# A change to a kernel

A Trainium2 kernel in Tile for eight cores. Each change is traced through the code before it is run; then its result is given, and at the end why.

## The inputs

From the reference program:

~~~python
kernel_name = 'mk_decoder_postln_d1_seqx_r8_80e7e4'
~~~

The reference program's inputs, by name, type and shape, before any split over the cores:

~~~text
x: bfloat16 [4, 256, 512]
ctx_4096: bfloat16 [4, 1601, 512]
L0_attn_w_qkv: bfloat16 [512, 6144]
L0_attn_w_o: bfloat16 [4096, 512]
L0_xattn_Wq: bfloat16 [1536, 512]
L0_xattn_Wk: bfloat16 [384, 512]
L0_xattn_Wv: bfloat16 [384, 512]
L0_xattn_Wo: bfloat16 [512, 1536]
L0_ffn_lora_A: bfloat16 [8, 16, 512]
L0_ffn_lora_B: bfloat16 [8, 512, 16]
L0_ffn_W: bfloat16 [512, 512]
L0_ffn_bias: bfloat16 [512]
L0_ffn_lora_weights: bfloat16 [8]
~~~

## The kernel

This version passes the check below.

~~~python
import numpy as np
import ml_dtypes
from concourse import mybir, bass
from concourse.libnrt import PhysicalAddress, logical_to_physical_core_id, get_dma_mask_from_physical
BF = mybir.dt.bfloat16
F32 = mybir.dt.float32
AF = mybir.ActivationFunctionType
OP = mybir.AluOpType
AX = mybir.AxisListType
POOL = mybir.EngineType.Pool
PAIR = ("core_a", "core_b")
GROUPS = [list(range(8))]
EPS = 1e-5
SHIFT = 20.0
def input_shard_spec():
    return {
        "x": (PAIR, None, None),
        "ctx_4096": (PAIR, None, None),
        "L0_attn_w_o": ("hbm", None),
        "L0_xattn_Wq": ("hbm", None),
        "L0_xattn_Wk": ("hbm", None),
        "L0_xattn_Wv": ("hbm", None),
        "L0_xattn_Wo": (None, "hbm"),
    }
def _bf(a):
    return np.ascontiguousarray(a).astype(ml_dtypes.bfloat16)
def _tables():
    i = np.arange(128)
    eye = np.eye(128)
    mask = np.where(i[None, :] <= i[:, None], 0.0, -30000.0)
    tri = np.where(i[:, None] <= i[None, :], 1.0, 0.0)
    maskT = np.where(i[:, None] <= i[None, :], 0.0, -30000.0)
    cst = np.concatenate([eye, tri, maskT, -eye, mask], axis=1)
    inv = 1.0 / 10000.0 ** (np.arange(0, 128, 2, dtype=np.float32) / 128)
    fr = np.arange(256, dtype=np.float32)[None, :] * np.concatenate([inv, inv])[:, None]
    trig = _bf(np.concatenate([np.cos(fr), np.where(i[:, None] < 64, 1.0, -1.0) * np.sin(fr)], axis=1))
    return _bf(cst), trig
def kernel(tc, ins, outs):
    nc = tc.nc
    out = outs[0]
    cst_np, trig_np = _tables()
    cst_d = nc.inline_tensor(cst_np, name="cst_tab")
    trig_d = nc.inline_tensor(trig_np, name="trig_tab")
    TE, V, S, G, SP = nc.tensor, nc.vector, nc.scalar, nc.gpsimd, nc.sync
    with (
        tc.sbuf_pool(name="cs", bufs=1) as cs,
        tc.sbuf_pool(name="wk", bufs=3) as wk,
        tc.psum_pool(name="pa", bufs=2) as pa,
        tc.psum_pool(name="pb", bufs=2) as pb,
        tc.psum_pool(name="pc", bufs=2) as pc,
    ):
        def bank(shape=(128, 512), dt=F32):
            return pb.tile(list(shape), dt, name="bank", tag="bank")
        def aux(shape=(128, 512), dt=F32):
            return pc.tile(list(shape), dt, name="aux", tag="aux")
        def wide():
            return pa.tile([128, 2, 512], F32, name="wide", tag="wide")
        recv1 = cs.tile([128, 2, 512], BF, name="recv1")
        recv2 = cs.tile([128, 514], BF, name="recv2")
        fin = cs.tile([128, 8, 512], BF, name="fin")
        primed = cs.tile([128, 4], BF, name="primed")
        MANUAL = {mybir.EngineType.PE, mybir.EngineType.Activation, mybir.EngineType.DVE, mybir.EngineType.Pool}
        order = tc.manual_schedule(engines=MANUAL)
        order.__enter__()
        xs = cs.tile([128, 2, 512], BF, name="xs")
        SP.dma_start(out=xs[:], in_=ins["x"][0].rearrange("(t p) d -> p t d", p=128))
        cst = cs.tile([128, 640], BF, name="cst")
        idt = cs.tile([128, 128], BF, name="idt")
        S.dma_start(out=idt[:], in_=cst_d[:, 0:128])
        ident = idt[:]
        tri, maskT, negid, mask = (cst[:, i * 128:(i + 1) * 128] for i in range(1, 5))
        trig = cs.tile([128, 512], BF, name="trig")
        S.dma_start(out=trig[:], in_=trig_d[:, :])
        S.dma_start(out=cst[:, 128:384], in_=cst_d[:, 128:384])
        pid = SP.partition_id()
        hf = pid % 2
        act_pid = S.partition_id()
        slot_of = [(act_pid + 1) % 2, act_pid % 2]
        warm = cs.tile([128, 512], BF, name="warm")
        V.memset(warm[:], 0.0)
        epst = cs.tile([128, 1], F32, name="epst")
        V.memset(epst[:], EPS)
        S.preload_act_table_set("natural_log_exp_and_others")
        wp = bank()
        for i in range(6):
            TE.matmul(wp[:], lhsT=warm[:, 0:128], rhs=warm[:], start=True, stop=True)
        wqkv = ins["L0_attn_w_qkv"].rearrange("(k p) c -> p k c", p=128)
        wk_s = cs.tile([128, 4, 512], BF, name="wk_s")
        for i in range(2):
            SP.dma_start(out=wk_s[:, :, i * 256:(i + 1) * 256], in_=wqkv[:, :, bass.ds(hf * 512 + 4096 + i * 256, 256)])
        wq_s = [cs.tile([128, 4, 512], BF, name=f"wq_s{g}") for g in range(4)]
        wv_s = cs.tile([128, 4, 512], BF, name="wv_s")
        for i in range(2):
            SP.dma_start(out=wq_s[0][:, :, i * 256:(i + 1) * 256], in_=wqkv[:, :, bass.ds(hf * 2048 + i * 256, 256)])
        SP.dma_start(out=wv_s[:], in_=wqkv[:, :, bass.ds(hf * 512 + 5120, 512)])
        for g in range(1, 4):
            SP.dma_start(out=wq_s[g][:], in_=wqkv[:, :, bass.ds(hf * 2048 + g * 512, 512)])
        wo_s = cs.tile([128, 16, 512], BF, name="wo_s")
        wo_v = ins["L0_attn_w_o"].rearrange("(h p) c -> p h c", p=128)
        for g in range(2):
            SP.dma_start(out=wo_s[:, 8 * g:8 * g + 8, :], in_=wo_v[:, 8 * g:8 * g + 8, :])
        ctx = ins["ctx_4096"]
        wkT = cs.tile([128, 4, 192], BF, name="wkT")
        wvT = cs.tile([128, 4, 192], BF, name="wvT")
        wqT = cs.tile([128, 4, 768], BF, name="wqT")
        woT = cs.tile([128, 6, 512], BF, name="woT")
        SP.dma_start_transpose(out=wkT[:], in_=ins["L0_xattn_Wk"][:, :])
        SP.dma_start_transpose(out=wvT[:], in_=ins["L0_xattn_Wv"][:, :])
        ctxTl = cs.tile([128, 4, 16], BF, name="ctxTl")
        SP.dma_start_transpose(out=ctxTl[:], in_=ctx[0, 1585:1601])
        for c0, c1 in ((0, 512), (512, 1024), (1024, 1600)):
            t = cs.tile([128, 4, c1 - c0], BF, name=f"ctx_{c0}")
            SP.dma_start_transpose(out=t[:], in_=ctx[0, c0:c1])
            if c0 == 0:
                cparts = []
            cparts.append((c0, c1, t))
        SP.dma_start_transpose(out=wqT[:], in_=ins["L0_xattn_Wq"][:, :])
        SP.dma_start_transpose(out=woT[:], in_=ins["L0_xattn_Wo"][:, :])
        SP.dma_start(out=cst[:, 384:640], in_=cst_d[:, 384:640])
        xp = cs.tile([128, 2, 512], BF, name="xp")
        xtiles = ins["x"][0].rearrange("(t p) d -> t p d", p=128)
        SP.dma_start(out=xp[:, 1], in_=xtiles[bass.ds(hf, 1)].rearrange("t p d -> p (t d)"))
        SP.dma_start(out=xp[:, 0], in_=xtiles[bass.ds((pid + 1) % 2, 1)].rearrange("t p d -> p (t d)"))
        wf = cs.tile([128, 4, 512], BF, name="wf")
        SP.dma_start_transpose(out=wf[:], in_=ins["L0_ffn_W"][:, :])
        la = cs.tile([128, 512], BF, name="la")
        SP.dma_start(out=la[:], in_=ins["L0_ffn_lora_A"].rearrange("n r d -> (n r) d"))
        lb = cs.tile([128, 4, 8, 16], BF, name="lb")
        lbv = ins["L0_ffn_lora_B"].rearrange("n (t p) r -> t p n r", p=128)
        for t in range(4):
            SP.dma_start(out=lb[:, t], in_=lbv[t])
        bias = cs.tile([1, 512], BF, name="bias")
        SP.dma_start(out=bias[:], in_=ins["L0_ffn_bias"][None, :])
        lwt = cs.tile([1, 8], BF, name="lwt")
        SP.dma_start(out=lwt[:], in_=ins["L0_ffn_lora_weights"][None, :])
        ones = cs.tile([1, 128], BF, name="ones")
        V.memset(ones[:], 1.0)
        KT = cs.tile([97, 2, 1920], BF, name="KT")
        G.memset(KT[0:96, :, 1601:1664], 0.0)
        G.memset(KT[96:97], 1.0)
        VX = cs.tile([128, 15, 2, 97], BF, name="VX")
        G.memset(VX[:, :, :, 96:97], 1.0)
        xT = cs.tile([128, 4, 256], BF, name="xT")
        p = aux((128, 4, 256), BF)
        for k in range(4):
            for t in range(2):
                TE.transpose(p[:, k, t * 128:(t + 1) * 128], xs[:, t, k * 128:(k + 1) * 128], ident)
        for i in range(3):
            TE.matmul(wp[:], lhsT=warm[:, 0:128], rhs=warm[:], start=True, stop=True)
        V.tensor_copy(xT[:, 0:2, :], p[:, 0:2, :])
        S.copy(xT[:, 2:4, :], p[:, 2:4, :])
        cosb = trig[:, 0:256][:, None, :].to_broadcast([128, 2, 256])
        sinb = trig[:, 256:512][:, None, :].to_broadcast([128, 2, 256])
        maskTb = maskT[:, None, :].to_broadcast([128, 2, 128])
        trib = tri[:, None, None, :].to_broadcast([128, 2, 2, 128])
        kr = cs.tile([128, 4, 256], BF, name="kr")
        qr = cs.tile([128, 16, 256], BF, name="qr")
        vs = cs.tile([128, 2, 4, 129], BF, name="vs")
        G.memset(vs[:, :, :, 128:129], 1.0)
        yT = cs.tile([128, 16, 2, 128], BF, name="yT")
        rcs = cs.tile([128, 16, 2], F32, name="rcs")
        ascale = float(128 ** -0.5)
        live = {}
        def proj(key, w, c0):
            p = aux((128, 2, 256))
            for i in range(2):
                for k in range(4):
                    TE.matmul(p[:, i, :], lhsT=w[:, k, c0 + i * 128:c0 + (i + 1) * 128], rhs=xT[:, k, :], start=(k == 0), stop=(k == 3))
            q = wk.tile([128, 2, 256], BF, name="q_sb")
            S.copy(q[:], p[:])
            t1 = wk.tile([128, 2, 256], BF, name="t1")
            G.tensor_mul(t1[:], q[:], cosb)
            t2 = wk.tile([128, 2, 256], BF, name="t2")
            live[key] = (q, t1, t2)
        def turn(key):
            q, t1, t2 = live[key]
            V.tensor_mul(t2[0:64], q[64:128], sinb[64:128])
            V.tensor_mul(t2[64:128], q[0:64], sinb[0:64])
        def rope(key, dst):
            q, t1, t2 = live.pop(key)
            V.tensor_add(dst, t1[:], t2[:])
        def vproj(t):
            p = aux()
            for k in range(4):
                TE.matmul(p[:], lhsT=xT[:, k, t * 128:(t + 1) * 128], rhs=wv_s[:, k, :], start=(k == 0), stop=(k == 3))
            S.copy(vs[:, t, :, 0:128], p[:].rearrange("p (a d) -> p a d", a=4))
        def scores(pr_):
            h0, j = 2 * pr_, pr_ // 2
            s = wide()
            qv = qr[:, h0:h0 + 2, :].rearrange("p h (t q) -> p t h q", t=2)
            odd = pr_ % 2 == 1
            TE.matmul(s[:, 0, :], lhsT=kr[:, j, 0:128], rhs=qv, start=True, stop=not odd)
            if odd:
                TE.matmul(s[:, 0, 0:256], lhsT=ident, rhs=maskTb, start=False, stop=True)
            TE.matmul(s[:, 1, 0:256], lhsT=kr[:, j, 128:256], rhs=qr[:, h0:h0 + 2, 128:256], start=True, stop=not odd)
            if odd:
                TE.matmul(s[:, 1, 0:256], lhsT=ident, rhs=maskTb, start=False, stop=True)
            sf = s[:].rearrange("p a b -> p (a b)")
            pt = wk.tile([128, 3, 2, 128], BF, name="pt")
            S.activation(pt[:].rearrange("p a h q -> p (a h q)"), sf[:, 0:768], AF.Exp, scale=ascale)
            live["s", pr_] = pt
        def causal(pr_):
            pt = live["s", pr_]
            if pr_ % 2 == 0:
                G.tensor_mul(pt[:, 0:3:2], pt[:, 0:3:2], trib)
        def values(pr_):
            h0, j = 2 * pr_, pr_ // 2
            pt = live.pop(("s", pr_))
            yn = wk.tile([128, 2, 2, 128], BF, name="yn")
            for i in range(2):
                y = bank((128, 2, 129))
                TE.matmul(y[:, 0, :], lhsT=pt[:, 0, i, :], rhs=vs[:, 0, j, :], start=True, stop=True)
                TE.matmul(y[:, 1, :], lhsT=pt[:, 1, i, :], rhs=vs[:, 0, j, :], start=True, stop=False)
                TE.matmul(y[:, 1, :], lhsT=pt[:, 2, i, :], rhs=vs[:, 1, j, :], start=False, stop=True)
                rc = rcs[:, h0 + i, :]
                V.reciprocal(rc, y[:, :, 128])
                V.tensor_mul(yn[:, i], y[:, :, 0:128], rc[:, :, None].to_broadcast([128, 2, 128]))
            live["y", pr_] = yn
        def flip(pr_):
            yn = live.pop(("y", pr_))
            p = aux((128, 2, 2, 128), BF)
            for i in range(2):
                for t in range(2):
                    TE.transpose(p[:, i, t, :], yn[:, i, t, :], ident)
            for t in range(2):
                S.copy(yT[:, 2 * pr_:2 * pr_ + 2, bass.ds(slot_of[t], 1), :], p[:, :, t:t + 1, :])
        def exact_self():
            for pr_ in range(8):
                h0, j = 2 * pr_, pr_ // 2
                s = wide()
                for i in range(2):
                    h = h0 + i
                    TE.matmul(s[:, i, 0:128], lhsT=qr[:, h, 0:128], rhs=kr[:, j, 0:128], start=True, stop=False)
                    TE.matmul(s[:, i, 0:128], lhsT=ident, rhs=mask, start=False, stop=True)
                    TE.matmul(s[:, i, 128:384], lhsT=qr[:, h, 128:256], rhs=kr[:, j, :], start=True, stop=False)
                    TE.matmul(s[:, i, 256:384], lhsT=ident, rhs=mask, start=False, stop=True)
                mx = wk.tile([128, 2, 2], F32, name="mx")
                V.reduce_max(mx[:, 0, :], s[:, :, 0:128], axis=AX.X)
                V.reduce_max(mx[:, 1, :], s[:, :, 128:384], axis=AX.X)
                nm = wk.tile([128, 2, 2], F32, name="nm")
                V.tensor_scalar(nm[:], mx[:], -ascale, None, op0=OP.mult)
                pr = wk.tile([128, 2, 384], BF, name="pr")
                sm = wk.tile([128, 2, 2], F32, name="sm")
                for i in range(2):
                    S.activation(pr[:, i, 0:128], s[:, i, 0:128], AF.Exp, bias=nm[:, 0, i:i + 1], scale=ascale, accum_out=sm[:, 0, i:i + 1])
                    S.activation(pr[:, i, 128:384], s[:, i, 128:384], AF.Exp, bias=nm[:, 1, i:i + 1], scale=ascale, accum_out=sm[:, 1, i:i + 1])
                rc = wk.tile([128, 2, 2], F32, name="rc")
                V.reciprocal(rc[:], sm[:])
                pts = wk.tile([128, 2, 384], BF, name="pts")
                for i in range(2):
                    V.tensor_scalar(pr[:, i, 0:128], pr[:, i, 0:128], rc[:, 0, i:i + 1], None, op0=OP.mult)
                    V.tensor_scalar(pr[:, i, 128:384], pr[:, i, 128:384], rc[:, 1, i:i + 1], None, op0=OP.mult)
                    q = aux((128, 3, 128), BF)
                    for c in range(3):
                        TE.transpose(q[:, c, :], pr[:, i, c * 128:(c + 1) * 128], ident)
                    V.tensor_copy(pts[:, i], q[:].rearrange("p c q -> p (c q)"))
                yp = aux((128, 2, 256))
                for i in range(2):
                    TE.matmul(yp[:, i, :], lhsT=vs[:, 0, j, 0:128], rhs=pts[:, i, 0:256], start=True, stop=False)
                    TE.matmul(yp[:, i, 128:256], lhsT=vs[:, 1, j, 0:128], rhs=pts[:, i, 256:384], start=False, stop=True)
                for t in range(2):
                    S.copy(yT[:, h0:h0 + 2, bass.ds(slot_of[t], 1), :], yp[:].rearrange("p h (t q) -> p h t q", t=2)[:, :, t:t + 1, :])
        ENG = [mybir.EngineType.PE, mybir.EngineType.Activation, mybir.EngineType.DVE, mybir.EngineType.Pool, mybir.EngineType.SP]
        def row_bad(dst, vals, n):
            g = wk.tile([128, n], F32, name="fl_g")
            V.tensor_scalar(g[:], vals, 1e-30, None, op0=OP.is_ge)
            V.scalar_tensor_tensor(g[:], vals, 1e20, g[:], op0=OP.is_le, op1=OP.mult)
            c = wk.tile([128, 1], F32, name="fl_c")
            V.reduce_sum(c[:], g[:], axis=AX.X)
            V.tensor_scalar(dst, c[:], -1.0, float(n), op0=OP.mult, op1=OP.add)
        onec = cs.tile([128, 1], BF, name="onec")
        V.memset(onec[:], 1.0)
        def k_proj(src, n, c0, kv, eng=None):
            p = aux()
            for k in range(4):
                TE.matmul(p[0:96, 0:n], lhsT=wkT[:, k, kv * 96:(kv + 1) * 96], rhs=src[:, k, :], start=(k == 0), stop=(k == 3))
            (eng or S.copy)(KT[0:96, kv, c0:c0 + n], p[0:96, 0:n])
        def v_proj(src, n, st, eng=None):
            p = aux()
            for k in range(4):
                TE.matmul(p[0:n, 0:192], lhsT=src[:, k, :], rhs=wvT[:, k, :], start=(k == 0), stop=(k == 3))
            (eng or V.tensor_copy)(VX[0:n, st, :, 0:96], p[0:n, 0:192].rearrange("p (a d) -> p a d", a=2))
        def v_proj4(src, st):
            p = wide()
            for i in range(4):
                for k in range(4):
                    TE.matmul(p[:, i // 2, (i % 2) * 192:(i % 2) * 192 + 192], lhsT=src[:, k, i * 128:(i + 1) * 128], rhs=wvT[:, k, :], start=(k == 0), stop=(k == 3))
                if i == 1:
                    yield
            S.copy(VX[:, st:st + 4, :, 0:96].rearrange("p (b i) a d -> p b (i a) d", b=2), p[:, :, 0:384].rearrange("p b (x d) -> p b x d", x=4))
            yield
        def v_pair(src, st):
            p = aux((128, 2, 192))
            for i in range(2):
                for k in range(4):
                    TE.matmul(p[:, i, :], lhsT=src[:, k, i * 128:(i + 1) * 128], rhs=wvT[:, k, :], start=(k == 0), stop=(k == 3))
            V.tensor_copy(VX[:, st:st + 2, :, 0:96], p[:].rearrange("p i (a d) -> p i a d", a=2))
        fill = []
        for c0, c1, t in cparts:
            w = min(512, c1 - c0)
            for kv in range(2):
                fill.append(lambda t=t, w=w, c0=c0, kv=kv: k_proj(t[:, :, 0:w], w, c0, kv))
        last = cs.tile([128, 4, 65], BF, name="ctx_last")
        def filler(n):
            for _ in range(n):
                if fill:
                    fill.pop(0)()
        def qproj(p):
            proj(p, wq_s[p // 2], (p % 2) * 256)
        def qd(p):
            return qr[:, 2 * p:2 * p + 2, :]
        proj("k0", wk_s, 0)
        turn("k0")
        qproj(0)
        turn(0)
        rope("k0", kr[:, 0:2, :])
        proj("k1", wk_s, 256)
        rope(0, qd(0))
        turn("k1")
        qproj(1)
        rope("k1", kr[:, 2:4, :])
        turn(1)
        vproj(0)
        vproj(1)
        rope(1, qd(1))
        qproj(2)
        turn(2)
        for p in range(8):
            scores(p)
            causal(p)
            if p + 2 < 8:
                rope(p + 2, qd(p + 2))
            if p + 3 < 8:
                qproj(p + 3)
            else:
                filler(1)
            if p >= 1:
                values(p - 1)
            if p + 3 < 8:
                turn(p + 3)
            if p >= 2:
                flip(p - 2)
        filler(1)
        values(7)
        flip(6)
        V.tensor_copy(last[:, :, 0:64], cparts[2][2][:, :, 512:576])
        V.tensor_copy(last[:, :, 64:65], ctxTl[:, :, 15:16])
        filler(1)
        with tc.collective(replica_groups=GROUPS, shared_outs=[recv1[:], recv2[:], fin[:], primed[:]], sems=8) as cc:
            def send(dst, src, sem, to_root=False):
                for arm in tc.SwitchCoreId([POOL], n=128):
                    me = arm.logical % 8
                    base = arm.logical - me
                    ps = arm.pa.phys
                    pd = logical_to_physical_core_id(base + (0 if to_root else me ^ 1), arm.node_id_4)
                    pp = PhysicalAddress.from_phys(pd)
                    cc.remote_dma(
                        dst(me), src, remote_sem=cc.sems[sem], pid=pp.pnc, routing_id=pp.rid,
                        dma_engine_mask=get_dma_mask_from_physical(ps, pd),
                    )
            def rstd(dst, var, eps, power):
                S.activation(dst, var, AF.Ln, bias=eps)
                S.activation(dst, dst, AF.Exp, scale=power)
            class LN:
                def __init__(self, z, eps=None):
                    self.z, self.eps = z, eps if eps is not None else epst
                    st = wk.tile([128, 6], F32, name="lnst")
                    V.bn_stats(st[:], z)
                    self.ag = wk.tile([128, 2], F32, name="lnag")
                    V.bn_aggr(self.ag[:], st[:])
                def scale(self):
                    self.rs = wk.tile([128, 1], F32, name="lnrs")
                    rstd(self.rs[:], self.ag[:, 1:2], self.eps[:], -0.5)
                def apply(self, dst):
                    V.tensor_scalar(dst, self.z, self.ag[:, 0:1], self.rs[:], op0=OP.subtract, op1=OP.mult)
            def layernorm(dst, z, eps=None):
                n = LN(z, eps)
                n.scale()
                n.apply(dst)
            QT = cs.tile([97, 2, 8, 128], BF, name="QT")
            G.memset(QT[96:97], -SHIFT * 96 ** 0.5)
            weT = cs.tile([128, 4, 512], BF, name="weT")
            wom = cs.tile([128, 6], F32, name="wom")
            bb = cs.tile([128, 512], BF, name="bb")
            lws = cs.tile([128, 8], F32, name="lws")
            lbs = cs.tile([128, 4, 8, 16], BF, name="lbs")
            lbT = cs.tile([128, 512], BF, name="lbT")
            def lora_scale():
                lwp = aux((128, 8))
                TE.matmul(lwp[:], lhsT=ones[:], rhs=lwt[:], start=True, stop=True)
                V.tensor_scalar(lws[:], lwp[:], 2.0, None, op0=OP.mult)
                for t in range(4):
                    G.tensor_mul(lbs[:, t], lb[:, t], lws[:, :, None].to_broadcast([128, 8, 16]))
                p = aux()
                TE.matmul(p[:], lhsT=ones[:], rhs=bias[:], start=True, stop=True)
                S.copy(bb[:], p[:])
            def lora_flip():
                p = aux((128, 512), BF)
                for t in range(4):
                    TE.transpose(p[:, t * 128:(t + 1) * 128], lbs[:, t].rearrange("p n r -> p (n r)"), ident)
                V.tensor_copy(lbT[:], p[:])
            def ffn_weight(k):
                p = aux()
                TE.matmul(p[:], lhsT=la[:, k * 128:(k + 1) * 128], rhs=lbT[:], start=True, stop=False, skip_group_check=True)
                TE.matmul(p[:, k * 128:(k + 1) * 128], lhsT=ident, rhs=ident, start=False, stop=True, skip_group_check=True)
                V.tensor_add(weT[:, k, :], wf[:, k, :], p[:])
            def ffn_all():
                for k in range(4):
                    ffn_weight(k)
            def center_wo():
                V.reduce_sum(wom[:], woT[:], axis=AX.X)
                V.tensor_scalar(wom[:], wom[:], -1.0 / 512, None, op0=OP.mult)
                for c in range(6):
                    V.tensor_scalar(woT[:, c, :], woT[:, c, :], wom[:, c:c + 1], None, op0=OP.add)
            def q_proj(h):
                p = aux((128, 2, 256))
                for i in range(2):
                    for k in range(4):
                        TE.matmul(p[0:96, i, :], lhsT=wqT[:, k, (h + i) * 96:(h + i + 1) * 96], rhs=x1T[:, k, :], start=(k == 0), stop=(k == 3))
                V.tensor_copy(QT[0:96, :, h:h + 2, :], p[0:96].rearrange("p h (t q) -> p t h q", t=2))
            def q_half(h, qt):
                p = aux((128, 2, 128))
                for i in range(2):
                    for k in range(4):
                        TE.matmul(p[0:96, i, :], lhsT=wqT[:, k, (h + i) * 96:(h + i + 1) * 96], rhs=x1T[:, k, qt * 128:(qt + 1) * 128], start=(k == 0), stop=(k == 3))
                V.tensor_copy(QT[0:96, qt, h:h + 2, :], p[0:96])
            x1 = cs.tile([128, 2, 512], BF, name="x1")
            x1T = cs.tile([128, 4, 256], BF, name="x1T")
            halfid = cs.tile([128, 128], BF, name="halfid")
            V.tensor_scalar(halfid[:], ident, 0.5, None, op0=OP.mult)
            def out_proj(z, t, h0, h1):
                for h in range(h0, h1):
                    TE.matmul(z[t][:], lhsT=yT[:, h, t, :], rhs=wo_s[:, h, :], start=(h == 0), stop=False, skip_group_check=True)
            def add_x(z, t):
                TE.matmul(z[t][:], lhsT=halfid[:], rhs=xp[:, t, :], start=False, stop=False, skip_group_check=True)
            def give(z, t, sem):
                snd1 = wk.tile([128, 512], BF, name=f"snd1_{t}", bufs=1)
                S.copy(snd1[:], z[t][:])
                send(lambda me: recv1[:, 1 - t, :], snd1[:], sem)
                cc.wait_inc(cc.sems[sem], 16, acquire=[recv1[:, 1 - t, :]])
            def take(z, t):
                TE.matmul(z[t][:], lhsT=ident, rhs=recv1[:, t, :], start=False, stop=True, skip_group_check=True)
                return LN(z[t][:])
            def flip_x1(t):
                p = aux((128, 4, 128), BF)
                for k in range(4):
                    TE.transpose(p[:, k, :], x1[:, t, k * 128:(k + 1) * 128], ident)
                V.tensor_copy(x1T[:, :, t * 128:(t + 1) * 128], p[:])
            rb = cs.tile([128, 4], BF, name="rb")
            V.memset(rb[:], 0.0)
            z1 = [bank(), bank()]
            out_proj(z1, 1, 0, 8)
            flip(7)
            out_proj(z1, 1, 8, 16)
            add_x(z1, 1)
            out_proj(z1, 0, 0, 2)
            give(z1, 1, 0)
            center_wo()
            out_proj(z1, 0, 2, 16)
            add_x(z1, 0)
            give(z1, 0, 1)
            v0 = v_proj4(cparts[0][2], 0)
            next(v0)
            n0 = take(z1, 0)
            next(v0)
            n0.scale()
            lora_scale()
            k_proj(cparts[2][2][:, :, 0:512], 512, 1024, 1)
            n0.apply(x1[:, 0, :])
            for kv in range(2):
                k_proj(last[:], 65, 1536, kv)
            flip_x1(0)
            v_proj(last[:], 65, 12, S.copy)
            v_pair(cparts[1][2][:, :, 0:256], 4)
            q_half(0, 0)
            q_half(2, 0)
            xscale = float(96 ** -0.5)
            rows = [128] * 12 + [65, 128, 128]
            groups = [(2 * g, 2 * g + 1) for g in range(7)] + [(14,)]
            OT = cs.tile([128, 2, 6, 128], BF, name="OT")
            xr = cs.tile([128, 2, 8], F32, name="xr")
            def exact_block(qt, kv):
                mx2 = wk.tile([128, 4, 4], F32, name="fx_mx", bufs=1)
                for h in range(4):
                    for c, (k0, w) in enumerate(((0, 512), (512, 512), (1024, 512))):
                        p = aux()
                        TE.matmul(p[:, 0:w], lhsT=QT[0:96, qt, 4 * kv + h, :], rhs=KT[0:96, kv, k0:k0 + w], start=True, stop=True)
                        V.reduce_max(mx2[:, h, c:c + 1], p[:, 0:w], axis=AX.X)
                    p = aux()
                    for k0, w, o in ((1536, 65, 0), (1664, 256, 65)):
                        TE.matmul(p[:, o:o + w], lhsT=QT[0:96, qt, 4 * kv + h, :], rhs=KT[0:96, kv, k0:k0 + w], start=True, stop=True)
                    V.reduce_max(mx2[:, h, 3:4], p[:, 0:321], axis=AX.X)
                m = wk.tile([128, 4], BF, name="fx_m", bufs=1)
                V.reduce_max(m[:], mx2[:], axis=AX.X)
                p = aux()
                for h in range(4):
                    TE.matmul(p[96:97, h * 128:(h + 1) * 128], lhsT=m[:, h:h + 1], rhs=negid, start=True, stop=True, tile_position=(0, 96))
                V.tensor_copy(QT[96:97, qt, 4 * kv:4 * kv + 4, :], p[96:97, :].rearrange("p (h q) -> p h q", h=4))
                acc = aux((128, 4, 97))
                for st in range(15):
                    n = rows[st]
                    p = aux()
                    TE.matmul(p[:], lhsT=KT[:, kv, st * 128:(st + 1) * 128], rhs=QT[:, qt, 4 * kv:4 * kv + 4, :], start=True, stop=True)
                    e = wk.tile([128, 4, 128], BF, name="fx_e", bufs=2)
                    S.activation(e[0:n], p[0:n, :].rearrange("p (h q) -> p h q", h=4), AF.Exp, scale=xscale)
                    for h in range(4):
                        TE.matmul(acc[:, h, :], lhsT=e[0:n, h, :], rhs=VX[0:n, st, kv, :], start=(st == 0 and h == 0), stop=(st == 14), skip_group_check=True)
                rc = wk.tile([128, 4], F32, name="fx_r", bufs=1)
                V.reciprocal(rc[:], acc[:, :, 96])
                o = wk.tile([128, 4, 96], BF, name="fx_o", bufs=1)
                V.tensor_mul(o[:], acc[:, :, 0:96], rc[:, :, None].to_broadcast([128, 4, 96]))
                of = o[:].rearrange("p h d -> p (h d)")
                p = aux((128, 3, 128), BF)
                for c in range(3):
                    TE.transpose(p[:, c, :], of[:, c * 128:(c + 1) * 128], ident)
                V.tensor_copy(OT[:, qt, 3 * kv:3 * kv + 3, :], p[:])
            class Block:
                def __init__(self, qt, kv):
                    self.qt, self.kv, self.acc, self.e = qt, kv, None, {}
                def st(self, g):
                    p = wide()
                    for i, st in enumerate(groups[g]):
                        TE.matmul(p[:, i, :], lhsT=KT[:, self.kv, st * 128:(st + 1) * 128], rhs=QT[:, self.qt, 4 * self.kv:4 * self.kv + 4, :], start=True, stop=True)
                    n = len(groups[g])
                    e = wk.tile([128, 2, 4, 128], BF, name="pexp", bufs=4)
                    S.activation(e[:, 0:n].rearrange("p a h q -> p (a h q)"), p[:, 0:n].rearrange("p a b -> p (a b)"), AF.Exp, scale=xscale)
                    self.e[g] = e
                def av(self, g):
                    if self.acc is None:
                        self.acc = bank((128, 4, 97))
                    e = self.e.pop(g)
                    for i, st in enumerate(groups[g]):
                        n = rows[st]
                        for h in range(4):
                            TE.matmul(self.acc[:, h, :], lhsT=e[0:n, i, h, :], rhs=VX[0:n, st, self.kv, :], start=(st == 0 and h == 0), stop=(st == 14), skip_group_check=True)
                def end(self, meanwhile=None):
                    rc = xr[:, self.qt, 4 * self.kv:4 * self.kv + 4]
                    V.reciprocal(rc, self.acc[:, :, 96])
                    o = wk.tile([128, 4, 96], BF, name="xo")
                    V.tensor_mul(o[:], self.acc[:, :, 0:96], rc[:, :, None].to_broadcast([128, 4, 96]))
                    of = o[:].rearrange("p h d -> p (h d)")
                    if meanwhile:
                        meanwhile()
                    p = aux((128, 3, 128), BF)
                    for c in range(3):
                        TE.transpose(p[:, c, :], of[:, c * 128:(c + 1) * 128], ident)
                    V.tensor_copy(OT[:, self.qt, 3 * self.kv:3 * self.kv + 3, :], p[:])
            def run(steps, after={}):
                for i in range(len(steps) + 2):
                    if i < len(steps):
                        steps[i][0].st(steps[i][1])
                    if i >= 2:
                        b, g = steps[i - 2]
                        b.av(g)
                        if g == len(groups) - 1 and not (b.qt and b.kv):
                            b.end()
                        if (b.qt, b.kv, g) in after:
                            after[b.qt, b.kv, g]()
                    yield
            def exact_half(qt):
                for kv in range(2):
                    exact_block(qt, kv)
            HALVES = (slice(0, 256), slice(256, 512))
            def keep_warm(p, n):
                for _ in range(n):
                    TE.matmul(p[:, 0:256], lhsT=warm[:, 0:128], rhs=warm[:, 0:256], start=True, stop=True)
            def gather_own(z2, i):
                z, cols = z2[i][:, 0, 0:256], HALVES[i]
                TE.matmul(z, lhsT=ident, rhs=x1[:, 1, cols], start=True, stop=False, skip_group_check=True)
                TE.matmul(z, lhsT=ident, rhs=recv2[:, cols], start=False, stop=False, skip_group_check=True)
                for c in range(3):
                    TE.matmul(z, lhsT=OT[:, 1, c, :], rhs=woT[:, c, cols], start=False, stop=False, skip_group_check=True)
            def finish_own(z2, flags=False):
                z3 = [bank((128, 256)), bank((128, 256))]
                wm = z3[0]
                gather_own(z2, 1)
                for i, cols in enumerate(HALVES):
                    for c in range(3, 6):
                        TE.matmul(z2[i][:, 0, 0:256], lhsT=OT[:, 1, c, :], rhs=woT[:, c, cols], start=False, stop=(c == 5), skip_group_check=True)
                if flags:
                    mark_bad()
                zb = wk.tile([128, 512], BF, name="zb", bufs=1)
                st = wk.tile([128, 2, 6], F32, name="lnst2", bufs=1)
                S.copy(zb[:, 0:256], z2[0][:, 0, 0:256])
                S.copy(zb[:, 256:512], z2[1][:, 0, 0:256])
                if flags:
                    count_bad(z3[1][0:1, 0:2])
                keep_warm(wm, 1)
                V.bn_stats(st[:, 0, :], zb[:, 0:256])
                V.bn_stats(st[:, 1, :], zb[:, 256:512])
                ag = wk.tile([128, 2], F32, name="lnag")
                V.bn_aggr(ag[:], st[:])
                if flags:
                    copy_bad(z3[1][0:1, 0:2])
                zT = wk.tile([128, 4, 128], BF, name="zT", bufs=1)
                for i in range(2):
                    p = aux((128, 2, 128), BF)
                    for k in range(2):
                        TE.transpose(p[:, k, :], zb[:, (2 * i + k) * 128:(2 * i + k + 1) * 128], ident)
                    S.copy(zT[:, 2 * i:2 * i + 2], p[:])
                sd = wk.tile([128, 1], F32, name="sd", bufs=1)
                rstd(sd[:], ag[:, 1:2], epst[:], 0.5)
                keep_warm(wm, 2)
                eps = wk.tile([128, 1], F32, name="eps3", bufs=1)
                V.tensor_scalar(eps[:], ag[:, 1:2], EPS, EPS, op0=OP.add, op1=OP.mult)
                dsd = wk.tile([128, 128], BF, name="dsd", bufs=1)
                V.tensor_scalar(dsd[:], ident, sd[:], None, op0=OP.mult)
                for ks in ((0, 1), (2, 3)):
                    for i, cols in enumerate(HALVES):
                        for k in ks:
                            TE.matmul(z3[i][:], lhsT=zT[:, k, :], rhs=weT[:, k, cols], start=(k == 0), stop=False, skip_group_check=True)
                st3 = wk.tile([128, 2, 6], F32, name="lnst3", bufs=1)
                for i, cols in enumerate(HALVES):
                    TE.matmul(z3[i][:], lhsT=dsd[:], rhs=bb[:, cols], start=False, stop=True, skip_group_check=True)
                for i in range(2):
                    V.bn_stats(st3[:, i, :], z3[i][:])
                ag3 = wk.tile([128, 2], F32, name="lnag3", bufs=1)
                V.bn_aggr(ag3[:], st3[:])
                rs = wk.tile([128, 1], F32, name="rs3", bufs=1)
                rstd(rs[:], ag3[:, 1:2], eps[:], -0.5)
                nb = wk.tile([128, 1], F32, name="nb3", bufs=1)
                V.tensor_scalar(nb[:], ag3[:, 0:1], rs[:], -1.0, op0=OP.mult, op1=OP.mult)
                S.activation(x3[:, 256:512], z3[1][:], AF.Identity, scale=rs[:], bias=nb[:])
                V.tensor_scalar(x3[:, 0:256], z3[0][:], ag3[:, 0:1], rs[:], op0=OP.subtract, op1=OP.mult)
            x3 = cs.tile([128, 512], BF, name="x3")
            snd2 = cs.tile([128, 514], BF, name="snd2")
            V.memset(snd2[:, 512:514], 0.0)
            def late_keys():
                k_proj(x1T, 256, 1664, 0)
                for t in range(2):
                    v_proj(x1T[:, :, t * 128:(t + 1) * 128], 128, 13 + t)
            def q_rest():
                q_half(0, 1)
                q_half(2, 1)
            def second_kv():
                q_proj(4)
                q_proj(6)
                k_proj(x1T, 256, 1664, 1)
            def give_partner(sem):
                p = aux()
                for c in range(6):
                    TE.matmul(p[:], lhsT=OT[:, 0, c, :], rhs=woT[:, c, :], start=(c == 0), stop=(c == 5))
                V.tensor_copy(snd2[:, 0:512], p[:])
                send(lambda me: recv2[:], snd2[:], sem)
                cc.wait_inc(cc.sems[sem], 16, acquire=[recv2[:]])
            def check_a():
                row_bad(rb[:, 1:2], xr[:, 0, :], 8)
                V.tensor_add(snd2[:, 512:513], rb[:, 0:1], rb[:, 1:2])
            blocks = [Block(qt, kv) for qt in range(2) for kv in range(2)]
            steps = run([(b, g) for b in blocks for g in range(len(groups))],
                        {(0, 0, 3): q_rest, (0, 0, 5): second_kv, (0, 1, 1): ffn_all, (0, 1, 7): check_a, (1, 0, 1): lambda: give_partner(2)})
            next(steps)
            v_pair(cparts[1][2][:, :, 256:512], 6)
            n1 = take(z1, 1)
            next(steps)
            n1.scale()
            n1.apply(x1[:, 1, :])
            v_pair(cparts[2][2][:, :, 0:256], 8)
            next(steps)
            v_pair(cparts[2][2][:, :, 256:512], 10)
            flip_x1(1)
            next(steps)
            lora_flip()
            late_keys()
            next(steps)
            row_bad(rb[:, 0:1], rcs[:].rearrange("p h t -> p (h t)"), 32)
            order.__exit__(None, None, None)
            for _ in steps:
                pass
            bad = cs.tile([1, 2], mybir.dt.int32, name="bad")
            def mark_bad():
                row_bad(rb[:, 2:3], xr[:, 1, :], 8)
                V.tensor_add(rb[:, 1:2], snd2[:, 512:513], recv2[:, 512:513])
                V.tensor_add(rb[:, 2:3], rb[:, 2:3], rb[:, 1:2])
            def count_bad(p):
                TE.matmul(p, lhsT=onec[:], rhs=rb[:, 1:3], start=True, stop=True)
            def copy_bad(p):
                V.tensor_copy(bad[:], p)
            with tc.manual_schedule(engines=MANUAL):
                z2 = [wide(), wide()]
                blocks[-1].end(lambda: gather_own(z2, 0))
                finish_own(z2, True)
            any_bad = nc.values_load(bad[0:1, 1:2], engines=ENG, min_val=0, max_val=32768)
            with tc.If(any_bad > 0):
                shared_bad = nc.values_load(bad[0:1, 0:1], engines=ENG, min_val=0, max_val=32768)
                with tc.If(shared_bad > 0):
                    exact_self()
                    z = [bank(), bank()]
                    for t in (1, 0):
                        out_proj(z, t, 0, 16)
                        add_x(z, t)
                        give(z, t, 5 - t)
                    for t in range(2):
                        n = take(z, t)
                        n.scale()
                        n.apply(x1[:, t, :])
                        flip_x1(t)
                    for h in range(0, 8, 2):
                        q_proj(h)
                    late_keys()
                    k_proj(x1T, 256, 1664, 1)
                    exact_half(0)
                    give_partner(6)
                exact_half(1)
                z2 = [wide(), wide()]
                gather_own(z2, 0)
                finish_own(z2)
            send(lambda me: primed[:], rb[:], 7)
            send(lambda me: fin[:, me, :], x3[:], 3, to_root=True)
            root = SP.partition_id()
            ov = out.rearrange("b r d -> (b r) d").rearrange("(s p) d -> p s d", p=128)
            with tc.If(root == 0):
                SP.dma_start(out=ov[:, 0], in_=x3[:])
            cc.wait_inc(cc.sems[7], 16, acquire=[primed[:]])
            for arm in tc.SwitchCoreId([POOL], n=128):
                if arm.logical % 8 == 0:
                    ps0 = arm.pa.phys
                    tot = sum(
                        bin(get_dma_mask_from_physical(logical_to_physical_core_id(arm.logical + r, arm.node_id_4), ps0)).count("1")
                        for r in range(8)
                    )
                    cc.wait_inc(cc.sems[3], tot, acquire=[fin[:]])
        with tc.If(root == 0):
            SP.dma_start(out=ov[:, 1:8], in_=fin[:, 1:8])
~~~

## The check

Each version is built for the chip and then run in the instruction-level simulator with its race detector on. The run must end, and the outputs must be finite and agree with the reference within bounds. A version can fail by a data race, a semaphore race, a deadlock, NaN or inf, wrong values, a read of memory that it has not written, or a refusal by the build. The simulator fills memory that was never written with NaN and refuses most reads of bytes that still belong to an earlier tile. Tile gives a tile its slot at its first write; tiles of one tag take their slots in the order in which the code first writes them, while other ready work may be reordered; a deadlock over slots is found when the kernel is built.

## Change 1, to the kernel above

~~~diff
--- before.py
+++ after.py
@@ -295,6 +295,12 @@
                 for k in range(4):
                     TE.matmul(p[:, i, :], lhsT=src[:, k, i * 128:(i + 1) * 128], rhs=wvT[:, k, :], start=(k == 0), stop=(k == 3))
             V.tensor_copy(VX[:, st:st + 2, :, 0:96], p[:].rearrange("p i (a d) -> p i a d", a=2))
+        def k_last():
+            p = aux((128, 2, 65))
+            for kv in range(2):
+                for k in range(4):
+                    TE.matmul(p[0:96, kv, :], lhsT=wkT[:, k, kv * 96:(kv + 1) * 96], rhs=last[:, k, :], start=(k == 0), stop=(k == 3))
+            S.copy(KT[0:96, :, 1536:1601], p[0:96])
         fill = []
         for c0, c1, t in cparts:
             w = min(512, c1 - c0)
@@ -391,9 +397,10 @@
                 V.tensor_scalar(lws[:], lwp[:], 2.0, None, op0=OP.mult)
                 for t in range(4):
                     G.tensor_mul(lbs[:, t], lb[:, t], lws[:, :, None].to_broadcast([128, 8, 16]))
+            def spread_bias():
                 p = aux()
                 TE.matmul(p[:], lhsT=ones[:], rhs=bias[:], start=True, stop=True)
-                S.copy(bb[:], p[:])
+                V.tensor_copy(bb[:], p[:])
             def lora_flip():
                 p = aux((128, 512), BF)
                 for t in range(4):
@@ -418,12 +425,12 @@
                     for k in range(4):
                         TE.matmul(p[0:96, i, :], lhsT=wqT[:, k, (h + i) * 96:(h + i + 1) * 96], rhs=x1T[:, k, :], start=(k == 0), stop=(k == 3))
                 V.tensor_copy(QT[0:96, :, h:h + 2, :], p[0:96].rearrange("p h (t q) -> p t h q", t=2))
-            def q_half(h, qt):
+            def q_half(h, qt, copy=None):
                 p = aux((128, 2, 128))
                 for i in range(2):
                     for k in range(4):
                         TE.matmul(p[0:96, i, :], lhsT=wqT[:, k, (h + i) * 96:(h + i + 1) * 96], rhs=x1T[:, k, qt * 128:(qt + 1) * 128], start=(k == 0), stop=(k == 3))
-                V.tensor_copy(QT[0:96, qt, h:h + 2, :], p[0:96])
+                (copy or V.tensor_copy)(QT[0:96, qt, h:h + 2, :], p[0:96])
             x1 = cs.tile([128, 2, 512], BF, name="x1")
             x1T = cs.tile([128, 4, 256], BF, name="x1T")
             halfid = cs.tile([128, 128], BF, name="halfid")
@@ -459,21 +466,17 @@
             out_proj(z1, 0, 2, 16)
             add_x(z1, 0)
             give(z1, 0, 1)
-            v0 = v_proj4(cparts[0][2], 0)
-            next(v0)
+            k_last()
+            v_proj(last[:], 65, 12, S.copy)
             n0 = take(z1, 0)
-            next(v0)
             n0.scale()
+            list(v_proj4(cparts[0][2], 0))
+            n0.apply(x1[:, 0, :])
+            v_pair(cparts[1][2][:, :, 0:256], 4)
+            flip_x1(0)
             lora_scale()
-            k_proj(cparts[2][2][:, :, 0:512], 512, 1024, 1)
-            n0.apply(x1[:, 0, :])
-            for kv in range(2):
-                k_proj(last[:], 65, 1536, kv)
-            flip_x1(0)
-            v_proj(last[:], 65, 12, S.copy)
-            v_pair(cparts[1][2][:, :, 0:256], 4)
             q_half(0, 0)
-            q_half(2, 0)
+            q_half(2, 0, S.copy)
             xscale = float(96 ** -0.5)
             rows = [128] * 12 + [65, 128, 128]
             groups = [(2 * g, 2 * g + 1) for g in range(7)] + [(14,)]
@@ -648,21 +651,24 @@
                 V.tensor_add(snd2[:, 512:513], rb[:, 0:1], rb[:, 1:2])
             blocks = [Block(qt, kv) for qt in range(2) for kv in range(2)]
             steps = run([(b, g) for b in blocks for g in range(len(groups))],
-                        {(0, 0, 3): q_rest, (0, 0, 5): second_kv, (0, 1, 1): ffn_all, (0, 1, 7): check_a, (1, 0, 1): lambda: give_partner(2)})
+                        {(0, 0, 4): q_rest, (0, 0, 6): second_kv, (0, 1, 1): ffn_all, (0, 1, 7): check_a, (1, 0, 1): lambda: give_partner(2)})
             next(steps)
             v_pair(cparts[1][2][:, :, 256:512], 6)
             n1 = take(z1, 1)
             next(steps)
             n1.scale()
+            k_proj(cparts[2][2][:, :, 0:512], 512, 1024, 1, V.tensor_copy)
             n1.apply(x1[:, 1, :])
+            next(steps)
             v_pair(cparts[2][2][:, :, 0:256], 8)
+            flip_x1(1)
             next(steps)
             v_pair(cparts[2][2][:, :, 256:512], 10)
-            flip_x1(1)
+            lora_flip()
             next(steps)
-            lora_flip()
             late_keys()
             next(steps)
+            spread_bias()
             row_bad(rb[:, 0:1], rcs[:].rearrange("p h t -> p (h t)"), 32)
             order.__exit__(None, None, None)
             for _ in steps:
~~~

### Trace

1. The hunks in diff order.
 - `k_last` is new: an `aux` tile (128,2,65), and an S copy to `KT[0:96, :, 1536:1601]`.
 - `lora_scale` is split. `spread_bias` takes the bias broadcast, and `bb` is now copied by V.
 - `q_half` gains a `copy` argument for its write of `QT[0:96, qt, h:h+2]`.
 - After `give(z1, 0, 1)`, `k_last` and `v_proj(last)` come first. `v_proj4` then runs whole, `v_pair(…,4)` precedes `flip_x1(0)`, and `lora_scale` follows it. The `k_proj(…,1024,1)` call leaves this place, and one `q_half` copies with S.
 - The callback keys move: `q_rest` from (0,0,3) to (0,0,4), and `second_kv` from (0,0,5) to (0,0,6).
 - There are now six `next(steps)` instead of five before `order.__exit__`. `k_proj(…,1024,1)`, the `v_pair` calls, `flip_x1(1)`, `lora_flip`, `late_keys` and `spread_bias` are placed among them.

2. `k_last`: each of the two groups writes 65 fp32 columns in partitions 0 to 95. The tile takes 2*65*4 = 520 bytes, inside one 2 KiB bank. Does the second `start` damage the first group? The kv=0 group has had its four matmuls by then. The Trainium skill's PSUM page says that such a start clears bits and not data, so the kv=0 sums stay. The source `last` has columns 0:64 and 64:65 written by V before the collective opens. The S copy reads [96,2,65] and writes [96,2,65]. This closes, and it covers both kv as the removed loop did.

3. `spread_bias`: `ones` and `bias` are written early. V reads PSUM and writes `bb` in SBUF, which is legal. The first reader of `bb` is `finish_own`, traced later. `lora_scale` writes `lbs`, `lora_flip` comes after it, and `ffn_all` at (0,1,1) comes after both. No reader overtakes its writer.

4. `KT` for kv=1, columns 1024:1536: `fill` holds 6 lambdas, and the filler calls are p=5, 6, 7 plus two single ones, 5 in all. The sixth is the explicit `k_proj`. It is now issued after `next` number 2 (i=1), with V passed as `eng`. The first kv=1 scores come at i=8. The writer precedes that reader.

5. V tiles against `av` for block (0,0): trip i runs `st(i)` and then `av(i-2)`.
 - i=2 reads `VX` tiles 0 and 1, written by `v_proj4`.
 - i=4 reads tiles 4 and 5, written by `v_pair(…,4)`.
 - i=5 reads tiles 6 and 7, written after i=0.
 - i=6 reads tiles 8 and 9, written after i=2.
 - i=7 reads tiles 10 and 11, written after i=3.
 - i=8 reads 12 and 13, and i=9 reads 14, after `late_keys`, which runs before i=5.
 `flip_x1(1)` runs before i=3, so `late_keys` has all of `x1T`. `st(6)` reads `KT` columns 1536 to 1791: `k_last` supplies 1536:1601, the memset supplies 1601:1664, and `late_keys` supplies the rest. This closes.

6. Slots: `bank` has two slots, held by `z1[1]` and `z1[0]`. The accumulator of block (0,0) is first written at i=2. Both `n0.apply` and `n1.apply` are traced before that trip, so the slots can be released without a cycle. `wide` rotates between `v_proj4` (finished at once) and the score tiles, each read by its own exp. `pexp` has 4 buffers and the pipeline holds at most 3. No deadlock appears here.

7. `q_half(2, 0, S.copy)`: S reads PSUM partitions 0:96 and writes bf16 SBUF. It is legal, and `st(0)` of block (0,0) reads `QT[:, 0, 0:4]` after both halves have been traced.

8. `q_rest` at (0,0,4): `b, g = steps[i - 2]` with g=4 gives i=6. It writes `QT[0:96, 1, 0:4]`. Block (1,0) is entries 16 to 23 of the list, so its first `st` is at i=16. This is early enough.

9. `second_kv` at (0,0,6): the callback fires where steps[i-2] = (block (0,0), 6), so i=8. `len(groups)` is 8, so entries 0 to 7 are block (0,0) and entry 8 is block (0,1), g=0. Within one trip the first statement is `steps[i][0].st(steps[i][1])`, and the callback comes after `b.av(g)`. Does trip 8 therefore read the queries before they exist? Its `st(0)` has kv=1 and qt=0:
 `rhs=QT[:, self.qt, 4 * self.kv:4 * self.kv + 4, :]` = `QT[0:97, 0, 4:8, :]`.
 With the old key (0,0,5) the callback fired at i=7, one trip ahead of that read. With the new key, `q_proj(4)` and `q_proj(6)` are traced after it.

10. Does any other line write rows 0:96 of `QT[:, 0, 4:8]` earlier? `G.memset(QT[96:97], …)` covers only partition 96. `q_half(0, 0)` and `q_half(2, 0)` cover heads 0:4 of qt 0. `q_rest` covers heads 0:4 of qt 1. The `q_proj` loop in the fallback is traced far later, inside `tc.If`. So 96 partitions by 512 elements are unwritten at that read.

11. Could scheduling repair it? Trip 8 lies after `order.__exit__`, but dependencies follow the traced access history. The matmul's read is recorded before the write, giving a write-after-read edge that keeps `q_proj`'s copy behind the read. Every schedule reads the unwritten bytes.

12. Consequence: tiles 0 and 1 of block (0,1) use queries never written, which the simulator holds as NaN. `k_proj(x1T, 256, 1664, 1)` in the same callback is not itself late, since kv=1 columns from 1664 are first read by `st(6)` at i=14.

13. Weighing: the added operands are legal, and the slots, the banks and the other moved writers close. The move of `second_kv` leaves a certain read of never-written SBUF at trip 8, ordered that way by the trace itself, so it is not a race. NaN in scores and outputs would only be its consequence, and the read comes first. The forecast is a failure by reading unwritten memory.

Verdict before the run: it reads memory that it has not written, or goes out of bounds (chance of passing: 3 in 100).

### Result

The version read memory that it had not written, or went out of bounds.

~~~text
concourse.bass_interp.WorkerFailure: Worker process crashed during simulation: 1 (exit code 1), 2 (exit code 1), 3 (exit code 1), 4 (exit code 1), 5 (exit code 1), 6 (exit code 1), 7 (exit code 1), 8 (exit code 1)
Worker 1 raised RuntimeError: Attempt to read data for sbuf tensor QT_642 (id: 94) accessed memory that's partially uninitialized
(The other workers' errors are in this exception's `raised`, and on stderr.)
~~~

## Trying a fix

Step 9 found this fault: the message's `QT_642` is the tile `QT`, partially uninitialized because `second_kv` sits at key (0, 0, 6). The repair must have both `q_proj` calls traced before trip 8; only that key is at fault, so `q_rest` keeps (0, 0, 4).

~~~diff
--- before.py
+++ after.py
@@ -652,5 +652,5 @@
             blocks = [Block(qt, kv) for qt in range(2) for kv in range(2)]
             steps = run([(b, g) for b in blocks for g in range(len(groups))],
-                        {(0, 0, 4): q_rest, (0, 0, 6): second_kv, (0, 1, 1): ffn_all, (0, 1, 7): check_a, (1, 0, 1): lambda: give_partner(2)})
+                        {(0, 0, 4): q_rest, (0, 0, 5): second_kv, (0, 1, 1): ffn_all, (0, 1, 7): check_a, (1, 0, 1): lambda: give_partner(2)})
             next(steps)
             v_pair(cparts[1][2][:, :, 256:512], 6)
~~~

Key (0, 0, 5) fires in trip 7, so heads 4 to 7 of `QT` are written before trip 8 reads them. `late_keys` and `flip_x1(1)` still precede it, so `x1T` is complete. The two callbacks now fall in adjacent trips and share the two `aux` slots, but each tile is copied out at once. The remaining risk is a fault in the reordered prologue that the first one hid; its writers and slots close on recount, so a pass is likely. Chance of passing: 92 in 100.

The patched version passed the check.

The pass confirms that the one changed key removes the read of unwritten memory; the patched version was not run on a chip. The patch cures the fault, since both `q_proj` calls are now traced one trip before their reader. It gives up only the later place of `second_kv`. The code also allows its two `q_proj` calls to stand among the `next(steps)` lines after `flip_x1(1)`. The other hunks passed together, none tested alone.

## Why change 1 failed

The deciding rule is Tile's: dependencies follow the traced accesses, so traced order fixes which write a read sees. Before the change, key (0, 0, 5) kept these lines safe with a margin of one trip.

A chip would be harmed (not run). The matmuls for tiles 0 and 1, heads 4 to 7, would use whatever bytes SBUF held, and those scores enter the sums. The fallback tests only the range of reciprocals, so finite garbage could pass it.

The trace in hindsight. The forecast before the first run was right. Step 9 decided it by mapping the key to its trip and noting that `st` runs before the callback. Steps 10 and 11 hold as well: no earlier writer, and a fixed order of read and write.

Recounted: five fillers leave the sixth `fill` entry to the explicit `k_proj`. Six `next(steps)` cover trips 0 to 5, and `late_keys` falls after trip 4. The unwritten part is 96 partitions by 4*128 = 512 elements.

The patched version keeps the moved `k_proj`, `late_keys`, `k_last`, `spread_bias` and `q_rest`. Its pass agrees with the closings in steps 2 to 8. No second fault showed.

To carry over. When a callback that fills a tile is moved to a later key in a pipelined loop, convert the key to its trip number (here g+2 for block (0,0), and 8 more for each later block) and compare it with the trip of the first reader, counting the order of statements inside that one trip.
